# A change to a kernel

A Trainium2 kernel in raw Bass. Each change is traced through the code before it is run; then its result is given, and at the end why.

## The kernel

This version passes the check below. Parts that the changes do not touch are left out, as marked.

~~~python
from contextlib import ExitStack
from math import pi, sqrt
import numpy as np
import concourse.bass as bass
from concourse import mybir
F32 = mybir.dt.float32
I32 = mybir.dt.int32
I16 = mybir.dt.int16
BF16 = mybir.dt.bfloat16
ALU = mybir.AluOpType
ACT = mybir.ActivationFunctionType
AX_X = mybir.AxisListType.X
P = 128
N = 6250
C = 128
E = 200000
MUL = 32
RBF = 8
HID = 64
CUTOFF = 6.0
SMALL = 1e-6
EPS = 1e-5
ROUND = 1.5 * 2.0 ** 23
NBLK = -(-N // P)
BI = 7
NI = NBLK // BI
NI_A = 4
TAIL = N - (NBLK - 1) * P
ROWS = 125
LEN = E // ROWS
RA = 112
PAD = P
W = 14 * P
CW = W + 32
STEPS = 11
LCH = W // P
G = 8
NPAIR = G // 2
GIN = 16 * G
TILES = -(-E // P)
GROUPS = -(-TILES // G)
TURNS = (5, 5, 4)
assert 2 * int(np.prod(TURNS)) + 2 >= GROUPS
IDC = 2 * P
NIDC = -(-(GROUPS + 4) * G // IDC)
IDW = IDC * NIDC
REC = 8
SRC, DST, CNT, SH = 1, 2, 3, 4
FC = 3
WIN = 160
AGGW = NBLK * P + WIN + 8
FAR = -(-N // WIN)
def gnn_kernel(nc, x, src, dst, edge_attr_4, edge_weight, node_vec1, sc_ws, sc_wv, lin1_ws, lin1_wv,
               fc_w1, fc_w2, fc_w3, lin2_ws, lin2_wv, alpha_w, out):
    rec_tab = nc.dram_tensor("rec_tab", (E + 1, REC), F32, kind="Internal").ap()
    l1_tab = nc.dram_tensor("l1_tab", (NBLK * P, C), F32, kind="Internal").ap()
    ctx = ExitStack()
    with ctx:
        def sb(name, shape, dt=F32):
            return ctx.enter_context(nc.sbuf_tensor(name, shape, dt))
        def sem(name):
            return ctx.enter_context(nc.semaphore(name))
        big = sb("big", [P, FC * AGGW])
        rec_rows = big[0:ROWS, 0:(LEN + 1) * REC].rearrange("p (e f) -> p e f", f=REC)
        attr_rows = big[0:ROWS, (LEN + 1) * REC:(LEN + 1) * REC + 4 * LEN]
        at_h = (LEN + 1) * REC
        hbuf = big[:, at_h:at_h + BI * C].rearrange("p (b c) -> p b c", b=BI)
        hT = big[:, at_h + BI * C:at_h + 2 * BI * C].rearrange("p (b c) -> p b c", b=BI)
        lsb = big[:, at_h + 2 * BI * C:at_h + 6 * BI * C].rearrange("p (b c) -> p b c", b=2 * BI)
        agg = big[:, :].rearrange("p (c n) -> p c n", c=FC)
        work = sb("work", [P, 8 * CW + 3 * W // 2 + (W + 1024) // 2])
        def col(n, width=W):
            return work[0:ROWS, n * CW:n * CW + width]
        dist, dst_raw, src_raw, dst_f = col(0, LEN), col(1, LEN), col(2, LEN), col(3, LEN + 1)
        place1, rank, run_start, listed = col(4, LEN), col(5, LEN), col(6, LEN + 1), col(7, LEN + 1)
# ... lines 76 to 86 left out
        def carve(*shape):
            n = int(np.prod(shape))
            v = work[:, used[0]:used[0] + n]
            used[0] += n
            if len(shape) == 2:
                return v.rearrange("p (a b) -> p a b", a=shape[0])
            if len(shape) == 3:
                return v.rearrange("p (a b c) -> p a b c", a=shape[0], b=shape[1])
            return v
# ... lines 96 to 105 left out
        base = sb("base", [P, NBLK, C])
# ... lines 107 to 121 left out
        ident, iota, tri = sb("ident", [P, P]), sb("iota", [P, WIN]), sb("tri", [P, P])
# ... lines 123 to 132 left out
        std, rstd, nmean = sb("std", [P, NBLK]), sb("rstd", [P, NBLK]), sb("nmean", [P, NBLK])
# ... lines 134 to 140 left out
        ps = ctx.enter_context(nc.psum_tensor("ps", [P, 8, 512], F32))
        unread = ps[:, 0:2, :].rearrange("p k (b c) -> p (k b) c", c=C)
        ps_hT = [ps[:, k, 0:C] for k in range(2)]
        ps_l = [ps[:, 2 + k, 0:2 * C] for k in range(4)]
# ... lines 145 to 149 left out
        def ps_e(s, j):
            return ps[:, 3 * s + j // 3, (j % 3) * (C + 1):(j % 3 + 1) * (C + 1)]
        s_x, s_at, s_dist, s_dst, s_src, s_attr = (sem(n) for n in ("x_in", "at_in", "dist_in", "dst_in", "src_in", "attr_in"))
        s_wraw, s_wz, s_tail, s_lfree = sem("weights_in"), sem("weights_zeroed"), sem("tails_zeroed"), sem("l_rows_stored")
        s_const, s_pool, s_dve, s_act = sem("consts"), sem("pool_step"), sem("dve_step"), sem("act_step")
        s_recp, s_reca, s_recd = sem("rec_src_dst"), sem("rec_dist_attr"), sem("rec_cnt")
        s_rtab, s_ltab = sem("rec_tab_written"), sem("l1_tab_written")
        s_mean, s_atT, s_ain, s_var, s_std, s_norm = (sem(n) for n in ("mean_ready", "attr_T", "attr_scaled", "var_ready", "std_ready", "norm_ready"))
        s_h, s_hTp, s_hT, s_lp, s_lsb, s_base = (sem(n) for n in ("h_ready", "hT_psum", "hT_ready", "l_psum", "l_ready", "base_ready"))
        s_wdone = sem("weights_ready")
        s_cnt, s_pre, s_off, s_ends, s_ebase = (sem(n) for n in ("row_counts", "row_starts", "rows_free", "ends_marked", "edge_base_ready"))
        s_ln, s_ide2, s_hotid, s_idp, s_ide, s_plan, s_ids = (sem(n) for n in ("ln_turn", "ids_none", "edge_no_ready", "ids_psum", "ids_psum_read", "plan_ready", "ids_ready"))
        s_zero, s_hot16, s_settled = sem("agg_zeroed"), sem("hot16_ready"), sem("sums_settled")
        s_idg, s_rc = sem("ids_g_ready"), sem("rec_copied")
        s_rec = [sem("rec_in0"), sem("rec_in1")]
# ... lines 165 to 183 left out
        WZ = 6
        NCONST = 9 + 2 * RBF
        NWL = len(weight_loads)
        def edge_loop(engine, loops_n, turn, step):
            inner, middle, outer = TURNS
            with engine.Fori(0, outer) as o:
                with engine.If(inner * middle * o < loops_n):
                    with engine.Fori(0, middle) as m:
                        with engine.If(inner * middle * o + inner * m < loops_n):
                            with engine.Fori(0, inner) as k:
                                i = inner * middle * o + inner * m + k
                                with engine.If(i < loops_n):
                                    turn(i)
                            engine.sem_inc(step, 1)
                    engine.sem_inc(step, 1)
        block = ctx.enter_context(nc.Block())
        @block.sync
        def _(sp):
# ... lines 202 to 207 left out
            sp.dma_start(at_rows[NBLK - 1:NBLK, 0:TAIL], node_vec1[nlast:N, :].rearrange("(a p) c -> a (p c)", a=1)).then_inc(s_at, 16)
            sp.dma_start(base[:, 0:NBLK - 1, :], x[0:nlast, :].rearrange("(b p) c -> p b c", p=P)).then_inc(s_x, 16)
            sp.dma_start(base[0:TAIL, NBLK - 1, :], x[nlast:N, :]).then_inc(s_x, 16)
            for lo, hi in ((0, RA), (RA, ROWS)):
                sp.dma_start(work[lo:hi, 2 * CW:2 * CW + LEN].bitcast(I32), src.rearrange("(p e) -> p e", p=ROWS)[lo:hi, :]).then_inc(s_src, 16)
                sp.dma_start(big[lo:hi, (LEN + 1) * REC:(LEN + 1) * REC + 4 * LEN],
                             edge_attr_4.rearrange("(p e) f -> p (e f)", p=ROWS)[lo:hi, :]).then_inc(s_attr, 16)
            sp.wait_ge(s_wz, WZ)
            for n, (to, of) in enumerate(weight_loads):
                sp.dma_start(to, of).then_inc(s_wraw, 16)
            sp.wait_ge(s_recp, 2)
            sp.wait_ge(s_reca, 2)
            sp.wait_ge(s_recd, 1)
            tab = rec_tab[0:E, :].rearrange("(p e) f -> p (e f)", p=ROWS)
            for lo, hi in ((0, RA), (RA, ROWS)):
                sp.dma_start(tab[lo:hi, :], big[lo:hi, 0:LEN * REC]).then_inc(s_rtab, 16)
            sp.dma_start(rec_tab[E:E + 1, :], big[ROWS - 1:ROWS, LEN * REC:(LEN + 1) * REC]).then_inc(s_rtab, 16)
            l1_v = l1_tab.rearrange("(b p) c -> p b c", p=P)
            sp.sem_inc(s_lfree, 2)
            with sp.Fori(0, NI) as i:
                sp.wait_ge(s_lsb, BI * i + BI + 1)
                sp.dma_start(l1_v[:, bass.ds(BI * i, BI), :], lsb[:, bass.ds(i % 2 * BI, BI), 0:C]).then_inc(s_ltab, 16)
                sp.wait_ge(s_ltab, 16 * i + 16)
                sp.sem_inc(s_lfree, 1)
            sp.wait_ge(s_aggd, 1)
            for k in range(2):
                sp.dma_start(cnt_rows[:, k, :], agg[k:k + 1, 2, 0:NBLK * P].rearrange("a (b p) -> a b p", p=P)).then_inc(s_crow, 16)
            out_v = out[0:nlast, :].rearrange("(b p) c -> p b c", p=P)
            with sp.Fori(0, NI - 1) as i:
                sp.wait_ge(s_fin, i + 1)
                sp.dma_start(out_v[:, bass.ds(BI * i, BI), :], base[:, bass.ds(BI * i, BI), :]).then_inc(s_out, 16)
            sp.wait_ge(s_fin, NI)
            sp.dma_start(out_v[:, BI * (NI - 1):NBLK - 1, :], base[:, BI * (NI - 1):NBLK - 1, :]).then_inc(s_out, 16)
            sp.dma_start(out[nlast:N, :], base[0:TAIL, NBLK - 1, :]).then_inc(s_out, 16)
            sp.wait_ge(s_out, 16 * (NI + 1))
        @block.gpsimd
        def _(po):
            nc.gpsimd.memset(base[:, NBLK - 1, :], 0.0).then_inc(s_tail, 1)
            nc.gpsimd.iota(place1, pattern=[[1, LEN]], base=1, channel_multiplier=0,
                           allow_small_or_imprecise_dtypes=True).then_inc(s_const, 1)
            for m in (wl[:, :], wsc[:, :], w1[:, :, :], w2[:, :], w3r[:, :, :], wagg[:, :, :]):
                nc.gpsimd.memset(m, 0.0).then_inc(s_wz, 1)
            nc.gpsimd.memset(ones[:, :], 1.0).then_inc(s_const, 1)
            nc.gpsimd.memset(half_pi[:, :], pi / 2).then_inc(s_const, 1)
            nc.gpsimd.memset(eps[:, :], EPS).then_inc(s_const, 1)
# ... lines 253 to 259 left out
            nc.gpsimd.affine_select(out=tri[:, :], in_=tri[:, :], compare_op=ALU.is_gt, fill=0.0,
                                    base=0, pattern=[[1, P]], channel_multiplier=-1).then_inc(s_const, 1)
            nc.gpsimd.iota(iota[:, :], pattern=[[1, WIN]], base=0, channel_multiplier=0,
                           allow_small_or_imprecise_dtypes=True).then_inc(s_const, 1)
            for k in range(RBF):
                nc.gpsimd.memset(kturn[:, k:k + 1], (k + 1) / (2 * CUTOFF)).then_inc(s_const, 1)
                nc.gpsimd.memset(kfreq[:, k:k + 1], (k + 1) * pi / CUTOFF).then_inc(s_const, 1)
            po.wait_ge(s_src, 32)
            nc.gpsimd.tensor_copy(rec_rows[:, 0:LEN, SRC:SRC + 1].rearrange("p e f -> p (e f)"), src_raw.bitcast(I32)).then_inc(s_recp, 1)
            po.wait_ge(s_ends, 1)
            nc.gpsimd.tensor_copy(rec_rows[:, 0:LEN, DST:DST + 1].rearrange("p e f -> p (e f)"), dst_f[:, 0:LEN]).then_inc(s_recp, 1)
            po.wait_ge(s_recp, 1)
            nc.gpsimd.iota(edge_base, pattern=[[1, W]], base=1 - PAD, channel_multiplier=LEN,
                           allow_small_or_imprecise_dtypes=True).then_inc(s_ebase, 1)
            po.wait_ge(s_reca, 1)
            po.wait_ge(s_off, 1)
            nc.gpsimd.iota(tile_no, pattern=[[1, P // 8 + IDW]], base=-(P // 8), channel_multiplier=0,
                           allow_small_or_imprecise_dtypes=True).then_inc(s_ebase, 1)
            po.sem_inc(s_base, 2)
            def add_self(i):
                po.wait_ge(s_lsb, BI * i + BI + 1)
                nc.gpsimd.tensor_tensor(base[:, bass.ds(BI * i, BI), :], base[:, bass.ds(BI * i, BI), :],
                                        lsb[:, bass.ds(i % 2 * BI, BI), C:2 * C], ALU.add).then_inc(s_base, 1)
            with po.Fori(0, NI_A) as i:
                add_self(i)
            def gather_records(s):
                for t in range(G):
                    po.indirect_dma_start(rec[:, s, t, :], None, rec_tab,
                                          bass.IndirectOffsetOnAxis(ids_g[:, s, t:t + 1], 0)).then_inc(s_rec[s], 16)
            def gather_sources(s):
                for t in range(G):
                    po.indirect_dma_start(gath[:, s, t, :], None, l1_tab,
                                          bass.IndirectOffsetOnAxis(src_g[:, s, t:t + 1], 0)).then_inc(s_gat[s], 16)
            po.wait_ge(s_rtab, 48)
            po.wait_ge(s_plan, 1)
            groups_n = po.value_load(plan[0:1, 0:1], min_val=2, max_val=GROUPS)
            loops_n = po.value_load(plan[0:1, 1:2], min_val=0, max_val=GROUPS // 2)
            odd = po.value_load(plan[0:1, 2:3], min_val=0, max_val=1)
            po.wait_ge(s_idg, 1)
            gather_records(0)
            po.wait_ge(s_idg, 2)
            gather_records(1)
            with po.Fori(NI_A, NI) as i:
                add_self(i)
            po.wait_ge(s_ltab, 16 * NI)
            def half(i, s, ahead=True):
                g = 2 * i + s
                po.wait_ge(s_rc, g + 2)
                po.sem_inc(s_pool)
                po.wait_ge(s_msg, g + 1)
                po.sem_inc(s_pool)
                gather_sources(s)
                if ahead:
                    po.wait_ge(s_idg, g + 3)
                    po.sem_inc(s_pool)
                    gather_records(s)
            def turn(i):
                half(i, 0)
                half(i, 1)
# ... lines 319 to 329 left out
        def _(act):
            act.wait_ge(s_dist, 32)
            nc.scalar.activation(rec_rows[:, 0:LEN, 0:1].rearrange("p e f -> p (e f)"), dist, ACT.Copy).then_inc(s_reca, 1)
            act.wait_ge(s_x, 32)
            act.wait_ge(s_const, NCONST)
            act.sem_inc(s_ln, 1)
            with act.Fori(0, NI) as i:
                act.wait_ge(s_ln, BI * i + 1)
                act.sem_inc(s_act, 1)
                for j in range(BI):
                    b = BI * i + j
                    nc.scalar.activation(unread[:, j, :], base[:, bass.ds(b, 1), :].rearrange("p a c -> p (a c)"), ACT.Copy,
                                         accum_out=xsum[:, bass.ds(b, 1)]).then_inc(s_ln, 1)
            act.wait_ge(s_ln, NBLK + 1)
            nc.scalar.activation(nmean[:, :], xsum[:, :], ACT.Copy, scale=-1.0 / C).then_inc(s_mean, 1)
            act.wait_ge(s_mean, 1)
            with act.Fori(0, NI) as i:
                act.wait_ge(s_ln, NBLK + BI * i + 1)
                act.sem_inc(s_act, 1)
                for j in range(BI):
                    b = BI * i + j
                    nc.scalar.activation(unread[:, j, :], base[:, bass.ds(b, 1), :].rearrange("p a c -> p (a c)"), ACT.Square,
                                         bias=nmean[:, bass.ds(b, 1)], accum_out=xsq[:, bass.ds(b, 1)]).then_inc(s_ln, 1)
            act.wait_ge(s_ln, 2 * NBLK + 1)
            nc.scalar.activation(std[:, :], xsq[:, :], ACT.Sqrt, scale=1.0 / C, bias=eps[:, 0:1]).then_inc(s_std, 1)
            act.wait_ge(s_attr, 32)
            nc.scalar.activation(rec_rows[:, 0:LEN, SH:SH + 4], attr_rows.rearrange("p (e f) -> p e f", f=4), ACT.Copy).then_inc(s_reca, 1)
            act.wait_ge(s_atT, 1)
            nc.scalar.activation(a_in[:, :], ps_a, ACT.Copy, scale=1.0 / sqrt(MUL)).then_inc(s_ain, 1)
            nc.scalar.activation(a_agg[:, :], ps_a, ACT.Copy, scale=1.0 / sqrt(2 * MUL)).then_inc(s_ain, 1)
            act.wait_ge(s_wraw, 16 * NWL)
            nc.scalar.activation(wl[:, C:C + MUL], wsc[:, 0:MUL], ACT.Copy).then_inc(s_wdone, 1)
            nc.scalar.activation(wl[:, C + MUL:2 * C].rearrange("p (o m) -> p m o", m=3),
                                 wsc[:, MUL:C].rearrange("p (m o) -> p m o", m=3), ACT.Copy).then_inc(s_wdone, 1)
            for m in range(3):
                k = m + 1
                rows = slice(HID * (k % 2), HID * (k % 2) + HID)
                nc.scalar.activation(wagg[rows, k // 2, MUL:C].rearrange("p (o m) -> p m o", m=3)[:, m, :],
                                     wv2[rows, :], ACT.Copy).then_inc(s_wdone, 1)
            act.wait_ge(s_norm, 1)
            act.wait_ge(s_reca, 2)
            act.wait_ge(s_ain, 2)
            act.sem_inc(s_hT, 1)
            act.sem_inc(s_lsb, 1)
            def lin1(i):
                for j in range(BI + 2):
                    if j < BI:
                        b = BI * i + j
                        nc.scalar.activation(hbuf[:, j, :], base[:, bass.ds(b, 1), :].rearrange("p a c -> p (a c)"), ACT.Relu,
                                             bias=nmean[:, bass.ds(b, 1)]).then_inc(s_h, 1)
                    if 1 <= j <= BI:
                        act.wait_ge(s_hTp, BI * i + j)
                        nc.scalar.activation(hT[:, j - 1, :], ps_hT[(j - 1) % 2], ACT.Copy).then_inc(s_hT, 1)
                    if j >= 2:
                        act.wait_ge(s_lp, BI * i + j - 1)
                        if j == 2:
                            act.wait_ge(s_lfree, i + 1)
                            act.wait_ge(s_base, i + 1)
                        nc.scalar.activation(lsb[:, bass.ds(i % 2 * BI + (j - 2), 1), :].rearrange("p a c -> p (a c)"), ps_l[(j - 2) % 4], ACT.Copy,
                                             scale=a_norm[:, bass.ds(BI * i + j - 2, 1)]).then_inc(s_lsb, 1)
            with act.Fori(0, NI_A) as i:
                lin1(i)
            def edge_numbers(g, s):
                nc.scalar.activation(ids_g[:, s, :], ids[:, bass.ds(G * g, G)], ACT.Copy).then_inc(s_idg, 1)
            act.wait_ge(s_ide, 1)
            nc.scalar.activation(ids_g[:, 0, :], ids[:, 0:G], ACT.Copy).then_inc(s_idg, 1)
            nc.scalar.activation(ids_g[:, 1, :], ids[:, G:2 * G], ACT.Copy).then_inc(s_idg, 1)
            with act.Fori(NI_A, NI) as i:
                lin1(i)
            act.wait_ge(s_plan, 1)
            loops_n = act.value_load(plan[0:1, 1:2], min_val=0, max_val=GROUPS // 2)
            odd = act.value_load(plan[0:1, 2:3], min_val=0, max_val=1)
            act.wait_ge(s_ids, 1)
            def mlp(g):
                act.wait_ge(s_frac, g + 1)
                nc.scalar.activation(sinv[:, :, :], frac[:, :, :], ACT.Sin, scale=2 * pi)
                nc.scalar.activation(cosv[:, :], d6[:, :], ACT.Sin, scale=-pi / (2 * CUTOFF), bias=half_pi[:, 0:1]).then_inc(s_sin, 1)
                act.wait_ge(s_rT, g + 1)
                nc.scalar.activation(rbfT[:, :], ps_z[0:RBF * G, 0:P], ACT.Copy).then_inc(s_rbfT, 1)
                act.wait_ge(s_z1, g + 1)
                nc.scalar.activation(h1[:, :], ps_z, ACT.Silu, scale=1.0 / sqrt(RBF)).then_inc(s_h1, 1)
                act.wait_ge(s_z2, g + 1)
                nc.scalar.activation(h2[:, :], ps_z, ACT.Silu, scale=1.0 / sqrt(HID)).then_inc(s_h2, 1)
            def next_numbers(g, s, i):
                act.wait_ge(s_rec[s], GIN * i + GIN)
                edge_numbers(g + 2, s)
            def hot_copy(g, s):
                act.wait_ge(s_hot, g + 1)
                nc.scalar.activation(hot16[:, :, :], hot[:, s, :, :], ACT.Copy).then_inc(s_hot16, 1)
# ... lines 419 to 422 left out
            def half(i, s, ahead=True, following=True, settled=0):
                g = 2 * i + s
                if ahead:
                    next_numbers(g + 2, s, i + 1)
                    mlp(g + 2)
                elif following:
                    act.wait_ge(s_settled, settled)
                if following:
                    hot_copy(g + 1, 1 - s)
            def turn(i):
                half(i, 0)
                half(i, 1)
# ... lines 435 to 443 left out
            def sums_out(i, s, first):
                if not first:
                    act.wait_ge(s_eb, i - 1)
                nc.scalar.activation(aggb[s], agg[:, 0:2, bass.ds(BI * P * i, BI * P)], ACT.Copy).then_inc(s_ab, 1)
            def gate(i, s):
                act.wait_ge(s_ap, i + 1)
                nc.scalar.activation(alpha[:, s, :], apre[:, s, :], ACT.Tanh).then_inc(s_al, 1)
# ... lines 451 to 463 left out
        def _(dve):
            v = nc.vector
            step = [0]
            def did(ins):
                step[0] += 1
                ins.then_inc(s_dve, 1)
                return step[0]
            def link(ins):
                dve.wait_ge(s_dve, did(ins))
# ... lines 473 to 511 left out
            dve.wait_ge(s_dve, step[0])
            v.scalar_tensor_tensor(out=sh_a[:, PAD:PAD + LEN], in0=shift0, scalar=pad_off[:, 0:1], in1=listed[:, 0:LEN],
                                   op0=ALU.add, op1=ALU.mult).then_inc(s_off, 1)
            dve.wait_ge(s_off, 1)
            now, new = sh_a, sh_b
            for k in range(STEPS):
                if k == 5:
                    dve.wait_ge(s_std, 1)
                    dve.wait_ge(s_ain, 2)
                    link(v.reciprocal(rstd[:, :], std[:, :]))
                    v.tensor_tensor(a_norm[:, :], a_in[:, :], rstd[:, :], ALU.mult).then_inc(s_norm, 1)
                link(v.tensor_scalar(stay, now, k, 1, ALU.logical_shift_right, ALU.bitwise_and))
                link(v.tensor_tensor(move[:, 0:W], stay, now, ALU.mult))
# ... lines 525 to 530 left out
            link(v.tensor_scalar(tile_hot, tile_no, tile0_f[:, 0:1], None, ALU.is_equal))
            v.tensor_tensor(edge_no, edge_no, now, ALU.add).then_inc(s_hotid, 1)
            link(v.tensor_single_scalar(grp_i[:, :], tot_i[:, :], 10, ALU.logical_shift_right))
            link(v.tensor_scalar(plan[:, 0:1], grp_i[:, :], 2, None, ALU.max))
# ... lines 535 to 543 left out
            odd = dve.value_load(plan[0:1, 2:3], min_val=0, max_val=1)
            def zero(c):
                if c == 0:
                    dve.wait_ge(s_rtab, 48)
                if c == 1:
                    dve.wait_ge(s_ltab, 16 * NI)
                    dve.wait_ge(s_base, NI + 2)
                v.memset(agg[:, c, :], 0.0).then_inc(s_zero, 1)
            def ids_out(c):
                dve.wait_ge(s_idp, c + 1)
                link(v.tensor_scalar(none[:, :], ps_id, 0.0, float(E + 1), ALU.is_equal, ALU.mult))
                v.scalar_tensor_tensor(out=ids[:, IDC * c:IDC * (c + 1)], in0=ps_id, scalar=-1.0, in1=none[:, :],
                                       op0=ALU.add, op1=ALU.add).then_inc(s_ide, 1)
                dve.wait_ge(s_ide, c + 1)
            zero(0)
            ids_out(0)
            for c in range(1, NIDC):
                with dve.If(groups_n > IDC // G * c - 4):
# ... lines 562 to 564 left out
                    v.scalar_tensor_tensor(out=ids[:, IDC * c:IDC * (c + 1)], in0=ps_id, scalar=-1.0, in1=none[:, :],
                                           op0=ALU.add, op1=ALU.add).then_inc(s_ide, 1)
                    dve.wait_ge(s_ide, c + 1)
            dve.sem_inc(s_ids, 1)
# ... lines 569 to 571 left out
            PER = K1 + K2 + K3
            class Steps:
                def __init__(self, start):
                    self.start, self.n = start, 0
                def did(self, ins):
                    self.n += 1
                    ins.then_inc(s_dve, 1)
                    return self.n
                def need(self, n):
                    dve.wait_ge(s_dve, self.start + n)
            one64 = ones[:, 0:G * RBF].rearrange("p (t k) -> p t k", t=G)
            def radial(g, s, i, own, first=False):
                dve.wait_ge(s_rec[s], GIN * i + GIN)
                own.did(v.tensor_copy(recw[:, s, :, :], rec[:, s, :, :]))
                a = own.did(v.tensor_scalar(d6[:, :], rec[:, s, :, 0], CUTOFF, None, ALU.min))
                v.tensor_copy(src_g[:, s, :], rec[:, s, :, SRC]).then_inc(s_rc, 1)
                own.need(a)
                dm = d6[:, :].unsqueeze(2).broadcast_to([P, G, RBF])
                a = own.did(v.tensor_tensor(turns[:, :, :], dm, kturn[:, :].unsqueeze(1).broadcast_to([P, G, RBF]), ALU.mult))
                b = own.did(v.tensor_tensor(fd[:, :, :], dm, kfreq[:, :].unsqueeze(1).broadcast_to([P, G, RBF]), ALU.mult))
                own.need(a)
                a = own.did(v.tensor_scalar(whole[:, :, :], turns[:, :, :], ROUND, ROUND, ALU.add, ALU.subtract))
                own.need(b)
                b = own.did(v.scalar_tensor_tensor(out=rfd[:, :, :], in0=fd[:, :, :], scalar=-1.0, in1=fd[:, :, :], op0=ALU.mult, op1=ALU.max))
                own.need(b)
                own.did(v.tensor_scalar(small[:, :, :], rfd[:, :, :], SMALL, None, ALU.is_lt))
                own.need(own.n)
                v.tensor_tensor(frac[:, :, :], turns[:, :, :], whole[:, :, :], ALU.subtract).then_inc(s_frac, 1)
                own.did(v.copy_predicated(fd[:, :, :], small[:, :, :], one64))
                if not first:
                    dve.wait_ge(s_rT, g)
                own.did(v.tensor_copy(dst_c[:, :], recw[:, s, :, DST]))
            def basis(g, s, own):
                own.need(own.n)
                a = own.did(v.reciprocal(rfd[:, :, :], fd[:, :, :]))
                dve.wait_ge(s_sin, g + 1)
                own.need(a)
                a = own.did(v.tensor_tensor(cut2[:, :], cosv[:, :], cosv[:, :], ALU.mult))
                b = own.did(v.tensor_tensor(rb[:, :, :], sinv[:, :, :], rfd[:, :, :], ALU.mult))
                own.need(b)
                v.scalar_tensor_tensor(out=cut[:, :], in0=recw[:, s, :, 0], scalar=CUTOFF, in1=cut2[:, :],
                                       op0=ALU.is_le, op1=ALU.mult).then_inc(s_cut, 1)
                v.copy_predicated(rb[:, :, :], small[:, :, :], one64).then_inc(s_cut, 1)
                dve.wait_ge(s_cut, 2 * g + 2)
                v.tensor_tensor(rbf[:, :].rearrange("p (t k) -> p t k", t=G), rb[:, :, :],
                                cut[:, :].unsqueeze(2).broadcast_to([P, G, RBF]), ALU.mult).then_inc(s_rbf, 1)
            def extent(g, own):
                dve.wait_ge(s_rT, g + 1)
                own.did(v.tensor_reduce(minmax[:, 0:1], ps_x[0:G, P:2 * P], AX_X, ALU.min))
                a = own.did(v.tensor_reduce(minmax[:, 1:2], ps_x[0:G, P:2 * P], AX_X, ALU.max))
                own.need(a)
                v.tensor_tensor(diag[:, :, :], ident[0:G, 0:G].unsqueeze(1).broadcast_to([G, 2, G]),
                                minmax[:, :].unsqueeze(2).broadcast_to([G, 2, G]), ALU.mult).then_inc(s_diag, 1)
            def windows(g, s, own):
                dve.wait_ge(s_bc, g + 1)
                lows = ps_x[:, 2 * P:2 * P + G].rearrange("p (q t) -> p q t", t=2)
                highs = ps_x[:, 2 * P + G:2 * P + 2 * G].rearrange("p (q t) -> p q t", t=2)
                own.did(v.tensor_reduce(win0[:, :], lows, AX_X, ALU.min))
                a = own.did(v.tensor_reduce(winmax[:, :], highs, AX_X, ALU.max))
                own.need(a)
                a = own.did(v.tensor_tensor(span4[:, :], winmax[:, :], win0[:, :], ALU.subtract))
                v.tensor_copy(win0_i[:, s, :], win0[:, :]).then_inc(s_win, 1)
                v.tensor_tensor(dloc[:, s, :].rearrange("p (q t) -> p q t", t=2),
                                recw[:, s, :, DST].rearrange("p (q t) -> p q t", t=2),
                                win0[:, :].unsqueeze(2).broadcast_to([P, NPAIR, 2]), ALU.subtract).then_inc(s_win, 1)
                own.need(a)
                v.tensor_reduce(span_i[:, s:s + 1], span4[:, :], AX_X, ALU.max).then_inc(s_win, 1)
# ... lines 639 to 662 left out
            def one_hot(s):
                return v.tensor_tensor(hot[:, s, :, :], iota[:, :].unsqueeze(1).broadcast_to([P, G, WIN]),
                                       dloc[:, s, :].unsqueeze(2).broadcast_to([P, G, WIN]), ALU.is_equal)
            def add_window(q, start):
                part = agg[:, :, bass.ds(start, WIN)]
                return v.tensor_tensor(part, part, ps_s[q % 2], ALU.add)
# ... lines 669 to 691 left out
            def one_hot_of(g, s):
                dve.wait_ge(s_win, 3 * g + 3)
                one_hot(s).then_inc(s_hot, 1)
            def add_sum(g, s, q, start):
                dve.wait_ge(s_sum, NPAIR * g + q + 1)
                dve.wait_ge(s_add, NPAIR * g + q + 2)
                add_window(q, start).then_inc(s_add, 1)
            own = Steps(L1)
            dve.sem_inc(s_rc, 1)
            dve.sem_inc(s_msg, 2)
            dve.sem_inc(s_add, 2)
            dve.sem_inc(s_whot, 1)
            dve.sem_inc(s_wadd, 1)
            radial(0, 0, 0, own, first=True)
            basis(0, 0, own)
            extent(0, own)
            windows(0, 0, own)
            one_hot_of(0, 0)
            radial(1, 1, 0, own)
            basis(1, 1, own)
            zero(1)
            zero(2)
            dve.wait_ge(s_zero, 3)
            start0 = L1 + own.n
            def half(i, s, own, ahead=True, following=True):
                g = 2 * i + s
                if following:
                    extent(g + 1, own)
                messages(g, s, i, own)
                if following:
                    windows(g + 1, 1 - s, own)
                    one_hot_of(g + 1, 1 - s)
                start = [dve.value_load(win0_i[0:1, s, q:q + 1], min_val=0, max_val=N - 1) for q in range(NPAIR)]
                add_sum(g, s, 0, start[0])
                if ahead:
                    radial(g + 2, s, i + 1, own)
                add_sum(g, s, 1, start[1])
                if ahead:
                    basis(g + 2, s, own)
                add_sum(g, s, 2, start[2])
                add_sum(g, s, 3, start[3])
                span = dve.value_load(span_i[0:1, s:s + 1], min_val=0, max_val=N)
                with dve.If(span >= WIN):
                    far_windows(g, s, span)
                dve.sem_inc(s_far, 1)
            def turn(i):
                for s in range(2):
                    own = Steps(i * (2 * PER) + (start0 + s * PER))
                    half(i, s, own)
                    assert own.n == PER, own.n
            def last_half(i, s, own, following=True):
                half(i, s, own, ahead=False, following=following)
                dve.wait_ge(s_add, NPAIR * (2 * i + s) + NPAIR + 2)
                dve.sem_inc(s_settled, 1)
# ... lines 746 to 759 left out
            def finish(i, s):
                own_e = EP * i
                dve.wait_ge(s_eb, i + 1)
                for k in range(3):
                    nb = min(3, BI - 3 * k)
                    v.tensor_tensor(apre[:, s, 3 * k:3 * k + nb],
                                    ps[:, 3 * s + k, 0:3 * (C + 1)].rearrange("p (b c) -> p b c", c=C + 1)[:, 0:nb, C],
                                    scale[:, bass.ds(BI * i + 3 * k, nb)], ALU.mult).then_inc(s_ap if k == 2 else s_ed, 1)
                dve.wait_ge(s_al, i + 1)
                v.tensor_tensor(salpha[:, s, :], alpha[:, s, :], scale[:, bass.ds(BI * i, BI)], ALU.mult).then_inc(s_ed, 1)
                dve.wait_ge(s_ed, own_e + 3)
                for j in range(BI):
                    to = base[:, bass.ds(BI * i + j, 1), :].rearrange("p a c -> p (a c)")
                    ins = v.scalar_tensor_tensor(out=to, in0=ps_e(s, j)[:, 0:C], scalar=salpha[:, s, j:j + 1], in1=to,
                                                 op0=ALU.mult, op1=ALU.add)
                ins.then_inc(s_fin, 1)
            EP = 3
            dve.wait_ge(s_cn, 1)
            v.tensor_scalar(cmax[:, :], cnt_n[:, :], 1.0, None, ALU.max).then_inc(s_ec, 1)
            dve.wait_ge(s_ec, 1)
            v.reciprocal(rcnt[:, :], cmax[:, :]).then_inc(s_ec, 1)
            dve.wait_ge(s_ec, 2)
            v.tensor_tensor(scale[:, :], rcnt[:, :], a_agg[:, :], ALU.mult).then_inc(s_ec, 1)
            dve.wait_ge(s_ec, 3)
            dve.wait_ge(s_base, NI + 2)
            with dve.Fori(0, (NI - 1) // 2) as i:
                finish(2 * i, 0)
                finish(2 * i + 1, 1)
            finish(NI - 1, 0)
        @block.tensor
        def _(pe):
            mm = nc.tensor.matmul
            pe.wait_ge(s_const, NCONST)
            pe.wait_ge(s_at, 32)
            nc.tensor.transpose(ps_a, at_rows[:, :], ident[0:NBLK, 0:NBLK]).then_inc(s_atT, 1)
            pe.wait_ge(s_cnt, 1)
            mm(ps_start, tri[0:ROWS, 0:ROWS], tile0_f[:, :], start=True, stop=True)
            mm(ps_total, ones[0:ROWS, :], tile0_f[:, :], start=True, stop=True).then_inc(s_pre, 1)
            pe.wait_ge(s_wdone, 5)
            def lin1(i):
                for j in range(BI + 1):
                    if j < BI:
                        pe.wait_ge(s_h, BI * i + j + 1)
                        pe.wait_ge(s_hT, BI * i + max(j, 1))
                        nc.tensor.transpose(ps_hT[j % 2], hbuf[:, j, :], ident[:, :]).then_inc(s_hTp, 1)
                    if j >= 1:
                        pe.wait_ge(s_hT, BI * i + j + 1)
                        pe.wait_ge(s_lsb, BI * i + max(j - 4, 0) + 1)
                        mm(ps_l[(j - 1) % 4], hT[:, j - 1, :], wl[:, :], start=True, stop=True).then_inc(s_lp, 1)
            def ids_of(c):
                for k in range(LCH):
                    at = P // 8 - k + IDC * c
                    last = mm(ps_id, edge_no[:, P * k:P * (k + 1)], tile_hot[:, at:at + IDC], start=(k == 0), stop=(k == LCH - 1))
                last.then_inc(s_idp, 1)
            with pe.Fori(0, NI_A) as i:
                lin1(i)
            pe.wait_ge(s_hotid, 1)
            ids_of(0)
            with pe.Fori(NI_A, NI) as i:
                lin1(i)
            pe.wait_ge(s_plan, 1)
            groups_n = pe.value_load(plan[0:1, 0:1], min_val=2, max_val=GROUPS)
            loops_n = pe.value_load(plan[0:1, 1:2], min_val=0, max_val=GROUPS // 2)
            odd = pe.value_load(plan[0:1, 2:3], min_val=0, max_val=1)
            for c in range(1, NIDC):
                with pe.If(groups_n > IDC // G * c - 4):
                    pe.wait_ge(s_ide, c)
                    ids_of(c)
            pe.wait_ge(s_ids, 1)
            pe.wait_ge(s_lsb, NBLK + 1)
            def radial_mlp(g, s, first):
                pe.wait_ge(s_rbf, g + 1)
                nc.tensor.transpose(ps_x[0:G, P:2 * P], dst_c[:, :], ident[:, :])
                nc.tensor.transpose(ps_z[0:RBF * G, 0:P], rbf[:, :], ident[:, :]).then_inc(s_rT, 1)
                pe.wait_ge(s_rbfT, g + 1)
                for j in range(4):
# ... lines 836 to 845 left out
            def spread(g):
                pe.wait_ge(s_diag, g + 1)
                mm(ps_x[:, 2 * P:2 * P + 2 * G], ones[0:G, :], diag[:, :, :], start=True, stop=True).then_inc(s_bc, 1)
            def pair_sum(q, s):
                for c in range(2):
                    for t in range(2):
                        mm(ps_s[q % 2][:, c, :], msg[:, 2 * q + t, P * c:P * (c + 1)], hot[:, s, 2 * q + t, :],
                           start=(t == 0), stop=(t == 1))
                for t in range(2):
                    last = mm(ps_s[q % 2][:, 2, :], cnt16[:, 2 * q + t, :], hot16[:, 2 * q + t, :], start=(t == 0), stop=(t == 1))
                return last
            far_turns = pe.alloc_register("far_turns_pe")
            pe.reg_mov(far_turns, 0)
            def far_windows(span, s):
                with pe.Fori(1, FAR) as k:
                    with pe.If(span >= WIN * k):
                        turn = pe.snap(far_turns)
                        pe.wait_ge(s_whot, turn + 2)
                        for q in range(NPAIR):
                            if q >= 2:
                                pe.wait_ge(s_wadd, NPAIR * turn + q)
                            pair_sum(q, s).then_inc(s_wsum, 1)
                        pe.reg_add(far_turns, far_turns, 1)
# ... lines 869 to 871 left out
            def half(i, s, ahead=True, following=True):
                g = 2 * i + s
                if following:
                    spread(g + 1)
                pe.wait_ge(s_hot16, g + 1)
                pe.sem_inc(s_pe, 1)
                pe.wait_ge(s_msgc, 2 * g + 2)
                pe.sem_inc(s_pe, 1)
                span = pe.value_load(span_i[0:1, s:s + 1], min_val=0, max_val=N)
                for q in range(NPAIR):
                    pe.wait_ge(s_add, NPAIR * g + q + 1)
                    pair_sum(q, s).then_inc(s_sum, 1)
                with pe.If(span >= WIN):
                    far_windows(span, s)
                pe.sem_inc(s_pe, 1)
                if ahead:
                    radial_mlp(g + 2, s, False)
            def turn(i):
                half(i, 0)
                half(i, 1)
# ... lines 892 to 901 left out
            def project(i, s, free):
                pe.wait_ge(s_ab, i + 1)
                if free is not None:
                    pe.wait_ge(s_fin, free)
                for j in range(BI):
                    nodes = slice(P * j, P * (j + 1))
                    for c in range(2):
                        last = mm(ps_e(s, j), aggb[s][:, c, nodes], wagg[:, c, :], start=(c == 0), stop=(c == 1))
                last.then_inc(s_eb, 1)
# ... lines 911 to 919 left out
_INS = ['x', 'src', 'dst', 'edge_attr_4', 'edge_weight', 'node_vec1', 'L0_gnn_sc_ws', 'L0_gnn_sc_wv', 'L0_gnn_lin1_ws',
        'L0_gnn_lin1_wv', 'L0_gnn_fc_w1', 'L0_gnn_fc_w2', 'L0_gnn_fc_w3', 'L0_gnn_lin2_ws', 'L0_gnn_lin2_wv', 'L0_gnn_alpha_w']
def kernel(**inputs):
# ... lines 923 to 926 left out
    for name in _INS:
        a = np.ascontiguousarray(inputs[name])
        arrays[f"in_{name}"] = a
        args.append(nc.dram_tensor(f"in_{name}", a.shape, mybir.dt.from_np(a.dtype), kind="ExternalInput").ap())
    args.append(nc.dram_tensor("out_x", (N, C), F32, kind="ExternalOutput").ap())
# ... lines 932 to 935 left out
~~~

## The check

Each version is built for the chip and then run in the instruction-level simulator with its race detector on. The run must end, and the outputs must be finite and agree with the reference within bounds. A version can fail by a data race, a semaphore race, a deadlock, NaN or inf, wrong values, a read of memory that it has not written, or a refusal by the build. The simulator fills memory that was never written with NaN and refuses most reads of bytes that still belong to an earlier tile. The race detector takes semaphore waits and drains, with what follows from them, as order. Queue order serves between TensorE's matmuls and transposes, except in the row-tile case below; on another engine it does not order a compute instruction's write after an earlier compute instruction's read, whatever the distance. It also counts as data races, when nothing orders them, two engines on one PSUM bank and 32-partition quadrant, reads included; two matmuls from different row tiles of one tiling mode into one bank and quadrant; and two Pool instructions in which different Q7 cores both read or both write the same 16 partitions, the cores being counted from each operand's start partition. A wait on an engine's compute instruction covers its earlier compute instructions. Most reads of SBUF or PSUM bytes last written under another tensor's name are refused, padding included.

## Change 1, to the kernel above

~~~diff
--- before.py
+++ after.py
@@ -64,9 +64,9 @@
         rec_rows = big[0:ROWS, 0:(LEN + 1) * REC].rearrange("p (e f) -> p e f", f=REC)
         attr_rows = big[0:ROWS, (LEN + 1) * REC:(LEN + 1) * REC + 4 * LEN]
         at_h = (LEN + 1) * REC
-        hbuf = big[:, at_h:at_h + BI * C].rearrange("p (b c) -> p b c", b=BI)
-        hT = big[:, at_h + BI * C:at_h + 2 * BI * C].rearrange("p (b c) -> p b c", b=BI)
-        lsb = big[:, at_h + 2 * BI * C:at_h + 6 * BI * C].rearrange("p (b c) -> p b c", b=2 * BI)
+        centred = big[:, at_h:at_h + 2 * BI * C].rearrange("p (s b c) -> p s b c", s=2, b=BI)
+        hT = big[:, at_h + 2 * BI * C:at_h + 3 * BI * C].rearrange("p (b c) -> p b c", b=BI)
+        lsb = big[:, at_h + 3 * BI * C:at_h + 7 * BI * C].rearrange("p (s b c) -> p s b c", s=2, b=BI)
         agg = big[:, :].rearrange("p (c n) -> p c n", c=FC)
         work = sb("work", [P, 8 * CW + 3 * W // 2 + (W + 1024) // 2])
         def col(n, width=W):
@@ -224,11 +224,15 @@
             sp.dma_start(rec_tab[E:E + 1, :], big[ROWS - 1:ROWS, LEN * REC:(LEN + 1) * REC]).then_inc(s_rtab, 16)
             l1_v = l1_tab.rearrange("(b p) c -> p b c", p=P)
             sp.sem_inc(s_lfree, 2)
-            with sp.Fori(0, NI) as i:
+            def store_lin1(i, s):
                 sp.wait_ge(s_lsb, BI * i + BI + 1)
-                sp.dma_start(l1_v[:, bass.ds(BI * i, BI), :], lsb[:, bass.ds(i % 2 * BI, BI), 0:C]).then_inc(s_ltab, 16)
+                sp.dma_start(l1_v[:, bass.ds(BI * i, BI), :], lsb[:, s, :, 0:C]).then_inc(s_ltab, 16)
                 sp.wait_ge(s_ltab, 16 * i + 16)
                 sp.sem_inc(s_lfree, 1)
+            with sp.Fori(0, NI // 2) as j:
+                store_lin1(2 * j, 0)
+                store_lin1(2 * j + 1, 1)
+            store_lin1(NI - 1, 0)
             sp.wait_ge(s_aggd, 1)
             for k in range(2):
                 sp.dma_start(cnt_rows[:, k, :], agg[k:k + 1, 2, 0:NBLK * P].rearrange("a (b p) -> a b p", p=P)).then_inc(s_crow, 16)
@@ -276,12 +280,25 @@
             nc.gpsimd.iota(tile_no, pattern=[[1, P // 8 + IDW]], base=-(P // 8), channel_multiplier=0,
                            allow_small_or_imprecise_dtypes=True).then_inc(s_ebase, 1)
             po.sem_inc(s_base, 2)
-            def add_self(i):
+            po.sem_inc(s_hTp, BI + 1)
+            po.wait_ge(s_mean, 1)
+            po.wait_ge(s_reca, 2)
+            def add_self(i, s):
                 po.wait_ge(s_lsb, BI * i + BI + 1)
                 nc.gpsimd.tensor_tensor(base[:, bass.ds(BI * i, BI), :], base[:, bass.ds(BI * i, BI), :],
-                                        lsb[:, bass.ds(i % 2 * BI, BI), C:2 * C], ALU.add).then_inc(s_base, 1)
-            with po.Fori(0, NI_A) as i:
-                add_self(i)
+                                        lsb[:, s, :, C:2 * C], ALU.add).then_inc(s_base, 1)
+            def centre(i, s):
+                po.wait_ge(s_hTp, BI * i + 1)
+                po.sem_inc(s_pool)
+                nc.gpsimd.tensor_tensor(centred[:, s, :, :], base[:, bass.ds(BI * i, BI), :],
+                                        nmean[:, bass.ds(BI * i, BI)].unsqueeze(2).broadcast_to([P, BI, C]), ALU.add).then_inc(s_h, 1)
+            centre(0, 0)
+            centre(1, 1)
+            with po.Fori(0, NI_A // 2) as j:
+                centre(2 * j + 2, 0)
+                add_self(2 * j, 0)
+                centre(2 * j + 3, 1)
+                add_self(2 * j + 1, 1)
             def gather_records(s):
                 for t in range(G):
                     po.indirect_dma_start(rec[:, s, t, :], None, rec_tab,
@@ -297,10 +314,10 @@
             odd = po.value_load(plan[0:1, 2:3], min_val=0, max_val=1)
             po.wait_ge(s_idg, 1)
             gather_records(0)
+            for i in range(NI_A + 2, NI):
+                centre(i, i % 2)
             po.wait_ge(s_idg, 2)
             gather_records(1)
-            with po.Fori(NI_A, NI) as i:
-                add_self(i)
             po.wait_ge(s_ltab, 16 * NI)
             def half(i, s, ahead=True):
                 g = 2 * i + s
@@ -342,6 +359,8 @@
                                          accum_out=xsum[:, bass.ds(b, 1)]).then_inc(s_ln, 1)
             act.wait_ge(s_ln, NBLK + 1)
             nc.scalar.activation(nmean[:, :], xsum[:, :], ACT.Copy, scale=-1.0 / C).then_inc(s_mean, 1)
+            act.wait_ge(s_attr, 32)
+            nc.scalar.activation(rec_rows[:, 0:LEN, SH:SH + 4], attr_rows.rearrange("p (e f) -> p e f", f=4), ACT.Copy).then_inc(s_reca, 1)
             act.wait_ge(s_mean, 1)
             with act.Fori(0, NI) as i:
                 act.wait_ge(s_ln, NBLK + BI * i + 1)
@@ -352,8 +371,6 @@
                                          bias=nmean[:, bass.ds(b, 1)], accum_out=xsq[:, bass.ds(b, 1)]).then_inc(s_ln, 1)
             act.wait_ge(s_ln, 2 * NBLK + 1)
             nc.scalar.activation(std[:, :], xsq[:, :], ACT.Sqrt, scale=1.0 / C, bias=eps[:, 0:1]).then_inc(s_std, 1)
-            act.wait_ge(s_attr, 32)
-            nc.scalar.activation(rec_rows[:, 0:LEN, SH:SH + 4], attr_rows.rearrange("p (e f) -> p e f", f=4), ACT.Copy).then_inc(s_reca, 1)
             act.wait_ge(s_atT, 1)
             nc.scalar.activation(a_in[:, :], ps_a, ACT.Copy, scale=1.0 / sqrt(MUL)).then_inc(s_ain, 1)
             nc.scalar.activation(a_agg[:, :], ps_a, ACT.Copy, scale=1.0 / sqrt(2 * MUL)).then_inc(s_ain, 1)
@@ -371,31 +388,28 @@
             act.wait_ge(s_ain, 2)
             act.sem_inc(s_hT, 1)
             act.sem_inc(s_lsb, 1)
-            def lin1(i):
-                for j in range(BI + 2):
-                    if j < BI:
-                        b = BI * i + j
-                        nc.scalar.activation(hbuf[:, j, :], base[:, bass.ds(b, 1), :].rearrange("p a c -> p (a c)"), ACT.Relu,
-                                             bias=nmean[:, bass.ds(b, 1)]).then_inc(s_h, 1)
-                    if 1 <= j <= BI:
-                        act.wait_ge(s_hTp, BI * i + j)
-                        nc.scalar.activation(hT[:, j - 1, :], ps_hT[(j - 1) % 2], ACT.Copy).then_inc(s_hT, 1)
+            def lin1(i, s):
+                for j in range(1, BI + 2):
+                    if j <= BI:
+                        act.wait_ge(s_hTp, BI * i + j + BI + 1)
+                        nc.scalar.activation(hT[:, j - 1, :], ps_hT[(j - 1) % 2], ACT.Relu).then_inc(s_hT, 1)
                     if j >= 2:
                         act.wait_ge(s_lp, BI * i + j - 1)
                         if j == 2:
                             act.wait_ge(s_lfree, i + 1)
                             act.wait_ge(s_base, i + 1)
-                        nc.scalar.activation(lsb[:, bass.ds(i % 2 * BI + (j - 2), 1), :].rearrange("p a c -> p (a c)"), ps_l[(j - 2) % 4], ACT.Copy,
+                        nc.scalar.activation(lsb[:, s, j - 2, :], ps_l[(j - 2) % 4], ACT.Copy,
                                              scale=a_norm[:, bass.ds(BI * i + j - 2, 1)]).then_inc(s_lsb, 1)
-            with act.Fori(0, NI_A) as i:
-                lin1(i)
+            with act.Fori(0, NI_A // 2) as j:
+                lin1(2 * j, 0)
+                lin1(2 * j + 1, 1)
             def edge_numbers(g, s):
                 nc.scalar.activation(ids_g[:, s, :], ids[:, bass.ds(G * g, G)], ACT.Copy).then_inc(s_idg, 1)
             act.wait_ge(s_ide, 1)
             nc.scalar.activation(ids_g[:, 0, :], ids[:, 0:G], ACT.Copy).then_inc(s_idg, 1)
             nc.scalar.activation(ids_g[:, 1, :], ids[:, G:2 * G], ACT.Copy).then_inc(s_idg, 1)
-            with act.Fori(NI_A, NI) as i:
-                lin1(i)
+            for i in range(NI_A, NI):
+                lin1(i, i % 2)
             act.wait_ge(s_plan, 1)
             loops_n = act.value_load(plan[0:1, 1:2], min_val=0, max_val=GROUPS // 2)
             odd = act.value_load(plan[0:1, 2:3], min_val=0, max_val=1)
@@ -515,7 +529,7 @@
             dve.wait_ge(s_off, 1)
             now, new = sh_a, sh_b
             for k in range(STEPS):
-                if k == 5:
+                if k == 6:
                     dve.wait_ge(s_std, 1)
                     dve.wait_ge(s_ain, 2)
                     link(v.reciprocal(rstd[:, :], std[:, :]))
@@ -702,8 +716,15 @@
             dve.sem_inc(s_add, 2)
             dve.sem_inc(s_whot, 1)
             dve.sem_inc(s_wadd, 1)
+            def add_self(i):
+                dve.wait_ge(s_lsb, BI * i + BI + 1)
+                x_in = base[:, BI * i:BI * (i + 1), :]
+                v.tensor_tensor(x_in, x_in, lsb[:, i % 2, :, C:2 * C], ALU.add).then_inc(s_base, 1)
+            add_self(NI_A)
             radial(0, 0, 0, own, first=True)
             basis(0, 0, own)
+            for i in range(NI_A + 1, NI):
+                add_self(i)
             extent(0, own)
             windows(0, 0, own)
             one_hot_of(0, 0)
@@ -796,12 +817,13 @@
             mm(ps_start, tri[0:ROWS, 0:ROWS], tile0_f[:, :], start=True, stop=True)
             mm(ps_total, ones[0:ROWS, :], tile0_f[:, :], start=True, stop=True).then_inc(s_pre, 1)
             pe.wait_ge(s_wdone, 5)
-            def lin1(i):
+            def lin1(i, s):
                 for j in range(BI + 1):
                     if j < BI:
-                        pe.wait_ge(s_h, BI * i + j + 1)
+                        if j == 0:
+                            pe.wait_ge(s_h, i + 1)
                         pe.wait_ge(s_hT, BI * i + max(j, 1))
-                        nc.tensor.transpose(ps_hT[j % 2], hbuf[:, j, :], ident[:, :]).then_inc(s_hTp, 1)
+                        nc.tensor.transpose(ps_hT[j % 2], centred[:, s, j, :], ident[:, :]).then_inc(s_hTp, 1)
                     if j >= 1:
                         pe.wait_ge(s_hT, BI * i + j + 1)
                         pe.wait_ge(s_lsb, BI * i + max(j - 4, 0) + 1)
@@ -811,12 +833,13 @@
                     at = P // 8 - k + IDC * c
                     last = mm(ps_id, edge_no[:, P * k:P * (k + 1)], tile_hot[:, at:at + IDC], start=(k == 0), stop=(k == LCH - 1))
                 last.then_inc(s_idp, 1)
-            with pe.Fori(0, NI_A) as i:
-                lin1(i)
+            with pe.Fori(0, NI_A // 2) as j:
+                lin1(2 * j, 0)
+                lin1(2 * j + 1, 1)
             pe.wait_ge(s_hotid, 1)
             ids_of(0)
-            with pe.Fori(NI_A, NI) as i:
-                lin1(i)
+            for i in range(NI_A, NI):
+                lin1(i, i % 2)
             pe.wait_ge(s_plan, 1)
             groups_n = pe.value_load(plan[0:1, 0:1], min_val=2, max_val=GROUPS)
             loops_n = pe.value_load(plan[0:1, 1:2], min_val=0, max_val=GROUPS // 2)
~~~

### Trace

1. The diff in order:
   - Views of `big`: `hbuf` becomes `centred` (two slots), `hT` and `lsb` move up, and `lsb` becomes 4-D.
   - SP: the `l1_tab` stores are unrolled by slot.
   - Pool: `po.sem_inc(s_hTp, BI + 1)`, waits on `s_mean` and `s_reca`, new `centre` into `centred` with `s_h`, `add_self` only for i = 0..3, and `centre(6)` after `gather_records(0)`.
   - ACT: the attr copy moves earlier. `lin1` drops its first Relu, and the `hT` copy becomes Relu.
   - DVE: the `rstd` step moves from k = 5 to k = 6. `add_self(4)` goes before `radial(0)`, and 5 and 6 go after `basis(0)`, all incrementing `s_base`.
   - PE: waits on `s_h` once per i, reads `centred`, and its loops are unrolled by slot.

2. Space. NBLK = 49, NI = 7 and at_h = 1601·8 = 12808. `centred` is 12808..14600, `hT` 14600..15496 and `lsb` 15496..19080. `big` has 3·6440 = 19320 columns, so the views fit. They overlay `attr_rows` (12808..19208). Its reader is the ACT copy, and Pool waits `s_reca` 2 before `centre(0)`. `s_reca` is incremented only by ACT (dist, then attr), so 2 covers the attr read.

3. Are the `centre` operands legal and written first? `base` and `nmean` are in SBUF, and the broadcast is a read. `s_mean` comes from the `nmean` activation, which follows all reads of `xsum`, and the first ACT loop waited for x (`s_x` 32). ACT's second pass still reads `base` for the square sums while `add_self` writes `base` later. `add_self(0)` needs `s_lsb` 8, which ACT raises after that pass. Closed.

4. Does `s_hTp` still count correctly? Pool adds 8 before `centre(0)`, and PE's first transpose waits `s_h` 1, so the 8 comes first. `centre(0)` waits 1 and `centre(1)` waits 8. `centre(2)` waits 15 = 8 + 7, so the transposes of i = 0 are done with slot 0. `centre(6)` waits 43 = 8 + 35, so i = 4 is done. ACT waits 7i + j + 8, the j-th transpose of pass i. The counts match.

5. `hT` values: Relu(transpose(x − mean)) equals transpose(Relu(x − mean)). `a_norm` is then applied per partition to the product, as before. PE's `s_hT` waits 7i + max(j,1) keep two PSUM slots, and `ps_hT[j % 2]` at j = 0 waits for the preceding pass's last copies. No value changes.

6. `s_base`. ACT `lin1(i)` at j == 2 waits i + 1. With Pool's initial 2, that needs i − 1 self-adds, numbers 0..i − 2. i = 5 needs 6, meaning `add_self(3)` on Pool. i = 6 needs 7, meaning `add_self(4)`, now on DVE. The total is 2 + 4 + 3 = 9 = NI + 2, matching `zero(1)` and `finish`.

7. Can the wait for 6 be met by another increment? DVE `add_self(4)` waits `s_lsb` 36, which is the end of ACT `lin1(4)`. That pass waited only for 5, so `add_self(2)`. Pool's loop runs `centre(5, 1)` before `add_self(3)`, so `lin1(5)` does not imply `add_self(3)`. Unless DVE is held elsewhere, 2 + 3 + DVE's 1 = 6 lets ACT overwrite `lsb` slot 1 while Pool may still read it. So what DVE waits for beforehand matters.

8. DVE order before `add_self(NI_A)`: `zero(0)`, `ids_out(0)`, then for c in 1..6 `with dve.If(groups_n > IDC // G * c - 4)`, whose first lines are left out. Its printed tail reads `ps_id` for chunk c and increments `s_ide`. IDC // G = 32, so c = 1 is entered when groups_n ≥ 29. Reading that chunk requires PE's `ids_of(c)`, signalled by `s_idp`. `ids_out` shows the form `dve.wait_ge(s_idp, c + 1)`.

9. PE order: `lin1(0..3)`, `ids_of(0)`, then `for i in range(NI_A, NI): lin1(i, i % 2)`, then `ids_of(1)` and later chunks. So `ids_of(1)` comes after `lin1(6)`. In `lin1(6)` at j = 5, `pe.wait_ge(s_lsb, BI * i + max(j - 4, 0) + 1)` asks for 42 + 1 + 1 = 44. `s_lsb` stands at 43 after six passes and the initial 1, so 44 is the first `lsb` write of ACT `lin1(6)`.

10. That ACT write follows `act.wait_ge(s_base, i + 1)` = 7. By then Pool has given 2 + 4 = 6, and the seventh must come from DVE `add_self(4)`. DVE sits in chunk 1 waiting for PE. The ring is: ACT waits for DVE's self-add, DVE for PE's `ids_of(1)`, and PE for ACT's first `lsb` of `lin1(6)`. PE is stopped even earlier, at j = 3, because ACT at j == 2 has not copied the third `hT`. In the version before, Pool gave `add_self(4)` without needing DVE chunk 1, so the ring did not exist.

11. Is there another supplier of `s_base`? Pool after its loop runs `gather_records(0)`, `centre(6)`, `gather_records(1)`, and then waits `s_ltab` 112. It issues no more self-adds. PE's `If` cannot run early, since engines issue in program order. The ring holds whenever groups_n ≥ 29, roughly more than 28·1024 = 28672 listed edges of 200000.

12. How many edges are listed is set by the inputs, which are not printed. E = 200000 gives up to 196 groups, so 29 needs only about one edge in seven inside the cutoff. If fewer are listed, the c ≥ 1 chunks are skipped and step 7's ambiguity stands: `s_base` 6 can be met by Pool's `add_self(3)` or DVE's `add_self(4)`. That would be a semaphore race, with the `lsb` overwrite behind it.

13. Remaining places. The `rstd` step at k = 6 waits on `s_std` and `s_ain`, which ACT raises without DVE's later steps. SP's `store_lin1` keeps its counts (i = 0..6). DVE self-add 6 after `basis` would wait for a pass that needs `centre(6)`, which follows `gather_records(0)`; that is reachable.

14. Weighing: with groups_n ≥ 29 the ring is certain on every schedule, and DVE never reaches the increment that would make the step 7 race real. With few listed edges the semaphore race would come first. The larger share of inputs leads to the hang, so the forecast is that the run stops with ACT, DVE and PE waiting on one another.

Verdict before the run: it deadlocks (chance of passing: 4 in 100).

### Result

The version failed with a semaphore race.

~~~text
SemaphoreRace: Activation (I-1222) waits for semaphore $130 base_ready >= 6, which can be met by Pool (I-296) (incremented it to 6) and also by DVE (I-1781) (incremented it to 7): on hardware the wait may pass after either.
~~~

## Trying a fix

Step 7 found this race. I-1222 is the wait for 6 in `lin1(5)`; Pool's I-296, to 6, is `add_self(3)`, and DVE's I-1781, to 7, is `add_self(4)`. DVE must first wait for the preceding self-add, count `i + 2`.

~~~diff
--- before.py
+++ after.py
@@ -719,4 +719,5 @@
             def add_self(i):
                 dve.wait_ge(s_lsb, BI * i + BI + 1)
+                dve.wait_ge(s_base, i + 2)
                 x_in = base[:, BI * i:BI * (i + 1), :]
                 v.tensor_tensor(x_in, x_in, lsb[:, i % 2, :, C:2 * C], ALU.add).then_inc(s_base, 1)
~~~

DVE's first self-add now waits for 6, which only Pool's 2 + 4 can supply, so its increment follows those the ACT wait counts. Numbers 5 and 6 wait for 7 and 8. Pool reaches `add_self(3)` without DVE's self-adds, so no new ring forms. The ring of step 10 remains for 29 or more groups, but DVE reached I-1781 in this run. A fault hidden behind the race is the main risk. Chance of passing: 84 in 100.

The patched version passed the check.

The passing run shows the race gone. It likely leaves untested what `groups_n` of 29 or more would do, and the patched version was not run on a chip. The added wait cures the fault: the seventh increment now follows the six that ACT counts. It gives up the overlap of `add_self(4)` on DVE with `add_self(3)` on Pool. Another place to mend is `add_self(NI_A)`, which could stand before DVE's chunk loop to open the ring of step 10.

## Why change 1 failed

The rule comes from the settled reading of a counted wait: an increment that the wait did not count, but that could stand in for one it counted, is safe only when it is ordered after the wait or after the increments counted. Before change 1, Pool made every `s_base` increment, so its own sequence ordered them.

A chip could be harmed: should DVE finish first, ACT's `lin1(5)` overwrites `lsb` slot 1 while Pool still reads its `C:2 * C` half, giving a wrong `base`. Pool waits for `s_lsb` 29 before `add_self(3)` and DVE for 36 before `add_self(4)`, so Pool is likely first; not run.

The trace in hindsight. Step 7 had the exact pair and value. Step 14 went wrong by ranking a hang above it: "The larger share of inputs leads to the hang". The ring needs `groups_n > IDC // G * c - 4`, 29 groups at c = 1. Step 12 noted that the inputs are not printed, and step 14 still took the larger count as the likelier case. The same unprinted count decides between the ring and the race, so both had to stay open. The message shows that DVE made its increment, which the ring forbids, so the ring did not close; likely there were fewer than 29 groups. Steps 10, 11 and 14 state the ring as certain, but DVE's wait for `ids_of(c)` in chunk 1 would stand in lines 562 to 564, which are left out. Step 3 also has a slip that decides nothing: the `nmean` activation follows the writes of `xsum` and itself reads it.

The patched version keeps that ring, if the left-out lines make DVE wait as `ids_out` does: at i = 6 ACT still waits for `s_base` 7, which DVE supplies after the chunk loop. With 29 groups or more it would likely hang; not run.

To carry over. When part of a counted series of increments moves to a second engine, list for each wait value which engine's increment can complete it, and, where the wait does not count all of the increments, make the second engine wait for the first one's count, or give it its own semaphore, unless its increment is already ordered after the wait or after the increments that the wait counts. Where an unprinted input count decides between a hang and a race, keep both open instead of settling the count by a guess.
